# A change to a kernel

A Trainium2 kernel in raw Bass. Each change is traced through the code before it is run; then its result is given, and at the end why.

## The inputs

From the reference program:

~~~python
kernel_name = 'mk_early_fusion_d1_tok_img256_r4_0afba8'
~~~

The reference program's inputs, by name, type and shape:

~~~text
x: float32 [16, 1, 224, 224]
txt: float32 [16, 32, 64]
L0_tok_pe_w: float32 [64, 1, 4, 4]
L0_tok_pe_b: float32 [64]
L0_tok_pe_ng: float32 [64]
L0_tok_pe_nb: float32 [64]
L0_tok_n1g: float32 [2, 64]
L0_tok_n1b: float32 [2, 64]
L0_tok_qkv_w: float32 [2, 192, 64]
L0_tok_qkv_b: float32 [2, 192]
L0_tok_rpb: float32 [2, 169, 8]
L0_tok_proj_w: float32 [2, 64, 64]
L0_tok_proj_b: float32 [2, 64]
L0_tok_n2g: float32 [2, 64]
L0_tok_n2b: float32 [2, 64]
L0_tok_w1: float32 [2, 256, 64]
L0_tok_b1: float32 [2, 256]
L0_tok_w2: float32 [2, 64, 256]
L0_tok_b2: float32 [2, 64]
L0_attn_ln_g: float32 [64]
L0_attn_ln_b: float32 [64]
L0_attn_fwd_w_ih: float32 [192, 64]
L0_attn_fwd_w_hh: float32 [192, 64]
L0_attn_fwd_b_ih: float32 [192]
L0_attn_fwd_b_hh: float32 [192]
L0_attn_rev_w_ih: float32 [192, 64]
L0_attn_rev_w_hh: float32 [192, 64]
L0_attn_rev_b_ih: float32 [192]
L0_attn_rev_b_hh: float32 [192]
L0_attn_gate_w: float32 [64, 128]
L0_attn_gate_b: float32 [64]
L0_attn_out_w: float32 [64, 64]
L0_attn_out_b: float32 [64]
L0_ffn_router_w: float32 [8, 64]
L0_ffn_w1: float32 [8, 64, 64]
L0_ffn_b1: float32 [8, 64]
L0_ffn_w2: float32 [8, 64, 64]
L0_ffn_b2: float32 [8, 64]
~~~

## The kernel

This version passes the check below. Parts that the changes do not touch are left out, as marked.

~~~python
import concourse.bass as bass
from concourse import mybir
from contextlib import ExitStack
F32 = mybir.dt.float32
F16 = mybir.dt.float16
ACT = mybir.ActivationFunctionType
ALU = mybir.AluOpType
AX = mybir.AxisListType
NIMG, HB, C = 16, 8, 64
WS, GRID = 7, 56
SHIFT = WS // 2
NTOK = GRID * GRID
NTXT = 32
S = NTOK + NTXT
NW = GRID // WS
SC = WS * GRID
WT = WS * WS
NH, HD = 8, 8
KP = 64
EPS = 1e-5
LN_EXP = "natural_log_exp_and_others"
# ... lines 22 to 27 left out
def swin(nc, patches, wts, pew, vec, rpb, amask, hmask, consts, tok1, tok2):
    with ExitStack() as ctx:
        def sb(name, shape, dt=F32):
            return ctx.enter_context(nc.sbuf_tensor(name, shape, dt))
        def bank(name):
            return ctx.enter_context(nc.psum_tensor(name, [128, 512], F32))
# ... lines 34 to 39 left out
        ident = sb("ident", [128, 128])
        center = sb("center", [128, 128])
        mean = sb("mean", [128, 128])
        eps = sb("eps", [128, 1])
        rpb_l = sb("rpb_l", [128, 2, NH * WT])
        am = sb("am", [128, 4, NH * WT])
        bias = sb("bias", [128, 2, NH * WT])
        hm = sb("hm", [128, NH])
# ... lines 48 to 50 left out
        sq = [sb(f"sq{u}", [128, SC]) for u in (0, 1)]
        lnv = [sb(f"lnv{u}", [128, SC]) for u in (0, 1)]
        rs = [sb(f"rs{u}", [128, SC]) for u in (0, 1)]
        xn = [sb(f"xn{u}", [128, 512]) for u in (0, 1)]
# ... lines 55 to 59 left out
        R, RP = 4, 6
# ... lines 61 to 71 left out
        T = [bank(f"T{u}") for u in (0, 1)]
# ... lines 73 to 77 left out
        loaded = [sem(f"loaded{u}") for u in (0, 1)]
# ... lines 79 to 84 left out
        centered = {k: sem(f"centered_{k}") for k in "p12"}
        squared = {k: sem(f"squared_{k}") for k in "p12"}
        var_ready = {k: sem(f"var_ready_{k}") for k in "p12"}
        log_ready = {k: sem(f"log_ready_{k}") for k in "p12"}
        rstd_ready = {k: sem(f"rstd_ready_{k}") for k in "p12"}
        normed = {k: sem(f"normed_{k}") for k in "12"}
# ... lines 91 to 93 left out
        scores, biased, max_ready, shifted = sem("scores"), sem("biased"), sem("max_ready"), sem("shifted")
        exps, sum_ready, rcp_ready, probs = sem("exps"), sem("sum_ready"), sem("rcp_ready"), sem("probs")
# ... lines 96 to 98 left out
        up_done, gelu_done, down_done = sem("up_done"), sem("gelu_done"), sem("down_done")
# ... lines 100 to 102 left out
        def steps(eng, body, between=None):
# ... lines 104 to 127 left out
        def _(sp):
# ... lines 129 to 133 left out
            def ends(layer, s, q, u, wraps):
                head = (WS - SHIFT) * GRID
                base = (q * 2 + u) * NTOK
# ... lines 137 to 139 left out
            def body(layer, s, q, wraps):
                n = layer * NS + s * 4 + q
                for u in (0, 1):
                    sp.wait_ge(x_free, n * 2 + u + 1)
                    src, dst = (patches, px[u]) if layer == 0 else (tok1, x[u])
                    for at, c0, c1 in ends(0, s, q, u, False) if layer == 0 else ends(1, s, q, u, wraps):
                        sp.dma_start(dst[:, c0:c1], src[:, bass.ds(at, c1 - c0)]).then_inc(loaded[u], 16)
                for u in (0, 1):
                    sp.wait_ge(x_free, n * 2 + u + 3)
                    out = tok1 if layer == 0 else tok2
                    for at, c0, c1 in ends(layer, s, q, u, wraps):
                        sp.dma_start(out[:, bass.ds(at, c1 - c0)], xo[u][:, c0:c1]).then_inc(stored[u], 16)
# ... lines 152 to 159 left out
        def _(pe):
            mm = nc.tensor.matmul
# ... lines 162 to 181 left out
            def body(layer, s, q, wraps):
                n = layer * NS + s * 4 + q
                m = n * 2
                W = lambda blk: w[:, layer, blk, :]
# ... lines 186 to 250 left out
        def _(act):
            A = nc.scalar.activation
# ... lines 253 to 262 left out
            def body(layer, s, q, wraps):
# ... lines 264 to 313 left out
        def _(pool):
            TT = nc.gpsimd.tensor_tensor
            def body(layer, s, q, wraps):
                n = layer * NS + s * 4 + q
                m = n * 2
                for i in range(16 + PROB_LAG):
                    if i < 16:
                        pool.wait_ge(max_ready, m * 8 + i + 1)
                        TT(s2[i % R][:], s1[i % R][:], mx[i % R][:].unsqueeze(2).broadcast_to([128, NH, WT]),
                           ALU.subtract).then_inc(shifted, 1)
                    if i >= PROB_LAG:
                        j = i - PROB_LAG
                        if j >= RP:
                            pool.wait_ge(transposed, m * 8 + j - RP + 1)
                        pool.wait_ge(rcp_ready, m * 8 + j + 1)
                        TT(pn[j % RP][:, :, 0:WT], ex[j % R][:], rc[j % R][:].unsqueeze(2).broadcast_to([128, NH, WT]),
                           ALU.mult).then_inc(probs, 1)
# ... lines 331 to 333 left out
        def _(dve):
# ... lines 335 to 341 left out
            for l in (0, 1):
                V.tensor_tensor(vf[:, l, 0:3], G[l][:, 0:3], v[:, l * LV + QB:l * LV + VB + 1], ALU.add)
                last = V.tensor_tensor(vf[:, l, 4:8], G[l][:, 4:8], v[:, l * LV + B1:l * LV + B1 + 4], ALU.add)
# ... lines 345 to 358 left out
            def body(layer, s, q, wraps):
# ... lines 360 to 371 left out
                for u in (0, 1):
                    dve.wait_ge(rstd_ready["1"], m + u + 1)
                    for (a, w0, nw, c0, c1), (b, *_) in zip(windowed(G[u][:, 0:SC], layer), windowed(rs[u][:], layer)):
                        last = V.tensor_tensor(window_cols(xn[u], w0, nw, c0, c1), a, b, ALU.mult)
                    last.then_inc(normed["1"], 1)
                def blockdiag(i):
# ... lines 378 to 380 left out
                    V.scalar_tensor_tensor(kbd[i % 2][:], G[u][:, a * WT:(a + 1) * WT].unsqueeze(1).broadcast_to([128, NH, WT]),
                                           vf[:, layer, 1:2], hm[:].unsqueeze(2).broadcast_to([128, NH, WT]),
                                           ALU.add, ALU.mult).then_inc(kbd_ready, 1)
                blockdiag(0)
                for i in range(16 + SUM_LAG):
                    if i < 15:
                        blockdiag(i + 1)
                    if i < 16:
                        dve.wait_ge(scores, m * 8 + i + 1)
                        V.tensor_tensor(s1[i % R][:].rearrange("p h k -> p (h k)"), P[i % 2][:, 0:NH * WT],
                                        bias[:, 1 if i % 8 == NW - 1 else 0, :], ALU.add).then_inc(biased, 1)
                        dve.wait_ge(biased, m * 8 + i + 1)
                        V.tensor_reduce(mx[i % R][:], s1[i % R][:], AX.X, ALU.max).then_inc(max_ready, 1)
                    if i >= SUM_LAG:
                        j = i - SUM_LAG
                        dve.wait_ge(exps, m * 8 + j + 1)
                        V.tensor_reduce(sm[j % R][:], ex[j % R][:], AX.X, ALU.add).then_inc(sum_ready, 1)
                        dve.wait_ge(sum_ready, m * 8 + j + 1)
                        V.reciprocal(rc[j % R][:], sm[j % R][:]).then_inc(rcp_ready, 1)
                for u in (0, 1):
                    dve.wait_ge(proj_biased, m + u + 1)
                    for a, w0, nw, c0, c1 in windowed(x[u][:], layer):
                        last = V.tensor_tensor(a, window_cols(lnv[u], w0, nw, c0, c1), a, ALU.add)
                    last.then_inc(res_added, 1)
                for u in (0, 1):
                    dve.wait_ge(rstd_ready["2"], m + u + 1)
                    V.tensor_tensor(xn[u][:, 0:SC], G[u][:, 0:SC], rs[u][:], ALU.mult).then_inc(normed["2"], 1)
                for u in (0, 1):
                    dve.wait_ge(down_done, m + u + 1)
                    dve.wait_ge(stored[u], n * 32 + 1)
                    V.scalar_tensor_tensor(xo[u][:], O[u][:, 0:SC], col(layer * LV + B2), x[u][:],
                                           ALU.add, ALU.add).then_inc(x_free, 1)
            def between(k):
                dve.wait_ge(x_free, 2 * (NS if k == 0 else NS + 4 * (NW - 1)) + 2)
                for c in (0, 1):
                    last = V.tensor_tensor(bias[:, c, :], rpb_l[:, 1, :], am[:, 2 * k + c, :], ALU.add)
# ... lines 417 to 424 left out
def prepare(nc, consts, tok, txt, xparts, resid):
    Q = 4
    with ExitStack() as ctx:
# ... lines 428 to 431 left out
        center, mean = sb("center", [128, 128]), sb("mean", [128, 128])
        eps = sb("eps", [128, 2])
        each = lambda name, dt=F32: [sb(f"{name}{u}", [128, ROW], dt) for u in range(Q)]
        x, sq, l1, l2, r1, r2, xs, res = (each(k) for k in ("x", "sq", "l1", "l2", "r1", "r2", "xs", "res"))
# ... lines 436 to 439 left out
        loaded = [sem(f"loaded{u}") for u in range(Q)]
        stored = [sem(f"stored{u}") for u in range(Q)]
        centered, squared, var_ready, logs, rstd, hi, full, norm1, done = (
            sem(k) for k in ("centered", "squared", "var_ready", "logs", "rstd", "hi", "full", "norm1", "done"))
# ... lines 444 to 453 left out
        def _(sp):
            sp.dma_start(center[:], consts[1]).then_inc(consts_loaded, 16)
            sp.dma_start(mean[:], consts[2]).then_inc(consts_loaded, 16)
            rows = tok.rearrange("p (b t) -> p b t", b=HB)
            def load(tile, u, nt):
                src = rows[:, :, bass.ds(tile * GRID, nt)] if nt == GRID else txt.rearrange("p (b t) -> p b t", b=HB)
                sp.dma_start(x[u][:, 0:HB * nt].rearrange("p (b t) -> p b t", b=HB), src).then_inc(loaded[u], 16)
            def store(tile, u, nt):
                sp.wait_ge(done, tile + 1)
                at = bass.ds(tile * ROW, HB * nt)
                for dst, t in ((xparts[0], xa[u]), (xparts[1], xb[u]), (resid, res[u])):
                    sp.dma_start(dst[:, at], t[:, 0:HB * nt]).then_inc(stored[u], 16)
# ... lines 466 to 476 left out
            for u in range(Q):
                sp.wait_ge(stored[u], 48 * (GRID // Q + (u == 0)) + 1)
        @block.tensor
        def _(pe):
            pe.wait_ge(consts_loaded, 32)
            def body(n, us, nt):
                m, w = n * Q, HB * nt
                for u in us:
                    pe.wait_ge(loaded[u], 16 * n + 16)
                    nc.tensor.matmul(G[u][:, 0:w], center[:], x[u][:, 0:w], start=True, stop=True).then_inc(centered, 1)
                for u in us:
                    pe.wait_ge(squared, m + u + 1)
                    nc.tensor.matmul(O[u][:, 0:w], mean[:], sq[u][:, 0:w], start=True, stop=True).then_inc(var_ready, 1)
            tiles(pe, body)
        @block.scalar
        def _(act):
            A = nc.scalar.activation
            act.wait_ge(ready, 1)
            act.preload_act_table_set(LN_EXP)
            def body(n, us, nt):
                m, w = n * Q, HB * nt
                for u in us:
                    act.wait_ge(centered, m + u + 1)
                    A(sq[u][:, 0:w], G[u][:, 0:w], ACT.Square).then_inc(squared, 1)
                for u in us:
                    act.wait_ge(var_ready, m + u + 1)
                    A(l1[u][:, 0:w], O[u][:, 0:w], ACT.Ln, bias=eps[:, 0:1])
                    A(l2[u][:, 0:w], O[u][:, 0:w], ACT.Ln, bias=eps[:, 1:2], scale=1.0 + EPS).then_inc(logs, 1)
                    act.wait_ge(logs, m + u + 1)
                    A(r1[u][:, 0:w], l1[u][:, 0:w], ACT.Exp, scale=-0.5)
                    A(r2[u][:, 0:w], l2[u][:, 0:w], ACT.Exp, scale=-0.5).then_inc(rstd, 1)
            tiles(act, body)
        @block.vector
        def _(dve):
# ... lines 511 to 515 left out
            V.memset(res[0][:], 0.0).then_inc(ready, 1)
            dve.wait_ge(ready, 1)
            def body(n, us, nt):
                m = n * Q
                for u in us:
                    dve.wait_ge(rstd, m + u + 1)
                    dve.wait_ge(stored[u], n * 48 + 1)
                    c = by_image(G[u], nt)
                    V.scalar_tensor_tensor(by_token(xa[u], nt), c, HSCALE, by_image(r2[u], nt), ALU.mult, ALU.mult).then_inc(hi, 1)
                    V.scalar_tensor_tensor(by_token(xs[u], nt), c, HSCALE, by_image(r2[u], nt), ALU.mult, ALU.mult).then_inc(full, 1)
                    V.tensor_tensor(by_token(l1[u], nt), c, by_image(r1[u], nt), ALU.mult).then_inc(norm1, 1)
                    dve.wait_ge(full, m + u + 1)
                    V.tensor_tensor(xb[u][:, 0:HB * nt], xs[u][:, 0:HB * nt], xa[u][:, 0:HB * nt], ALU.subtract)
                    dve.wait_ge(norm1, m + u + 1)
                    V.tensor_tensor(by_token(res[u], nt), by_token(l1[u], nt), by_image(x[u], nt), ALU.add).then_inc(done, 1)
            tiles(dve, body)
def gru(nc, consts, wih, whh, gvec, xparts, hist):
    B, T = NIMG, T16
    with ExitStack() as ctx:
# ... lines 535 to 541 left out
        ident = sb("ident", [128, 128])
        ident_s = sb("ident_s", [128, 128], F16)
        bias = sb("bias", [128, 4])
# ... lines 545 to 576 left out
        def _(sp):
            for dst, src in ((wi[:].rearrange("p a b c -> p (a b c)"), wih), (flat(wh[:]), whh), (vecs[:], gvec),
                             (ident[:], consts[0])):
                sp.dma_start(dst, src).then_inc(weights_loaded, 16)
            def load(k, u):
                for p in (0, 1):
                    sp.dma_start(flat(x[:, u, 0, p]), xparts[p][:, bass.ds(k * (T * HB), T * HB)]).then_inc(x_loaded[u], 16)
                    sp.dma_start(flat(x[:, u, 1, p]), xparts[p][:, bass.ds((NBLK - 1 - k) * (T * HB), T * HB)])\
                        .then_inc(x_loaded[u], 16)
            load(0, 0)
            load(1, 1)
            def body(i, first, last):
                for u in (0, 1):
                    k = i * 2 + u
                    sp.wait_ge(h_ready, (k + 1) * T)
                    sp.dma_start(hist[:, bass.ds(k * (T * B), T * B)], flat(h[:, u])).then_inc(h_stored, 16)
                    if not last:
                        load(k + 2, u)
            blocks(sp, body)
            sp.wait_ge(h_stored, 16 * NBLK)
        PROJ = [(g, d, half, w, p) for g in range(3) for d in (0, 1) for half in (0, 1)
                for w, p in ((wi1, 0), (wi2, 0), (wi1, 1))]
        @block.tensor
        def _(pe):
            def mm(dst, a, b, start=False):
                return nc.tensor.matmul(dst, a, b, start=start, stop=True, skip_group_check=True)
# ... lines 603 to 613 left out
            def project(u, i):
                g, d, half, w, p = PROJ[i]
# ... lines 616 to 632 left out
            mm(NX[0][:, 0, :, 0], wh1[:, 2, :], zero[:]).then_inc(nh_ready, 1)
            def body(i, first, last):
                for u in (0, 1):
                    k = i * 2 + u
                    more = not (last and u == 1)
                    for j in range(T):
                        s = k * T + j
                        if more and j == 0:
                            pe.wait_ge(x_loaded[1 - u], (i + 1 + u) * 64)
                            set_biases(1 - u)
                        if more and j > 0:
                            for q in range(3 * (j - 1), min(3 * j, len(PROJ))):
                                project(1 - u, q)
                        if more or j < T - 1:
                            to = (u, j + 1) if j < T - 1 else (1 - u, 0)
                            pe.wait_ge(zh1_ready, s + 1)
                            state(zh1, *to, low=False)
                            pe.wait_ge(zh2_ready, s + 1)
                            state(zh2, *to, low=True)
                            pe.wait_ge(zn1_ready, s + 1)
                            state(zn1, *to, low=False)
                            pe.wait_ge(zn2_ready, s + 1)
                            state(zn2, *to, low=True, last=True)
            blocks(pe, body)
        @block.scalar
        def _(act):
            unscale = 1.0 / (HSCALE * WSCALE)
            def body(i, first, last):
                for u in (0, 1):
                    for j in range(T):
                        s = (i * 2 + u) * T + j
                        act.wait_ge(gates_ready, s + 1)
                        nc.scalar.activation(rz[:, :, :, 1], RZ[u][:, :, j, :], ACT.Sigmoid, scale=unscale).then_inc(rz_ready, 1)
                        act.wait_ge(rz_ready, s + 1)
                        nc.scalar.activation(omz[:], rz[:, 1, :, 1], ACT.Identity, scale=-HSCALE, bias=one_s[:])
                        act.wait_ge(pre_n_ready, s + 1)
                        nc.scalar.activation(n_[:], pre_n[:, :, 1], ACT.Tanh, scale=unscale).then_inc(n_ready, 1)
            blocks(act, body)
        @block.vector
        def _(dve):
# ... lines 673 to 690 left out
            for half in (0, 1):
                r = slice(C * half, C * half + C)
                chain(V.tensor_copy(wi1[r, half], wi_f[r]))
                chain(V.tensor_tensor(wi2[r, half], wi_f[r], wi1[r, half], ALU.subtract))
            chain(V.tensor_copy(wh1[:], wh[:]))
            chain(V.tensor_tensor(wh2[:], wh[:], wh1[:], ALU.subtract))
            for q in (0, 1):
                chain(V.tensor_scalar(bias_f[:, q, :], bias_f[:, q, :], bias[:, q:q + 1], None, ALU.add))
            side = flat(bias_f[:, 2:4]).rearrange("p (c e) -> p c e", e=2)
            for e, q in ((0, 3), (1, 2)):
                chain(V.tensor_scalar(side[:, :, e], side[:, :, e], bias[:, q:q + 1], None, ALU.add))
            chain(V.tensor_copy(bias1[:], bias_f[:]))
            V.tensor_tensor(bias2[:], bias_f[:], bias1[:], ALU.subtract).then_inc(ready, 1)
            def body(i, first, last):
                for u in (0, 1):
                    k = i * 2 + u
                    for j in range(T):
# ... lines 708 to 711 left out
                        V.tensor_tensor_scan(pre_n[:].rearrange("p b e -> p (b e)"), rz[:, 0].rearrange("p b e -> p (b e)"),
                                             NX[u][:, j].rearrange("p b e -> p (b e)"), 0.0, ALU.mult, ALU.add)\
                            .then_inc(pre_n_ready, 1)
                        if not (first and s == 0):
                            dve.wait_ge(h_ready, s)
                        V.tensor_tensor(zh1[:], rz[:, 1, :, 1], before, ALU.mult).then_inc(zh1_ready, 1)
                        V.tensor_tensor(zh[:], rz[:, 1, :, 1], before, ALU.mult).then_inc(zh_ready, 1)
                        dve.wait_ge(zh_ready, s + 1)
                        V.tensor_tensor(zh2[:], zh[:], zh1[:], ALU.subtract).then_inc(zh2_ready, 1)
                        dve.wait_ge(n_ready, s + 1)
                        V.tensor_tensor(zn1[:], n_[:], omz[:], ALU.mult).then_inc(zn1_ready, 1)
                        V.tensor_tensor(zn[:], n_[:], omz[:], ALU.mult).then_inc(zn_ready, 1)
                        dve.wait_ge(zn_ready, s + 1)
                        V.tensor_tensor(zn2[:], zn[:], zn1[:], ALU.subtract).then_inc(zn2_ready, 1)
                        if j == 0 and not first:
                            dve.wait_ge(h_stored, 16 * (k - 1))
                        V.tensor_tensor(h[:, u, j], zn[:], zh[:], ALU.add).then_inc(h_ready, 1)
            blocks(dve, body)
NE = 8
TT = 48
TC = TT * HB
CH = TC // 128
MSTEP = S // TT // 2
MV_OB, MV_GB, MV_B1 = 0, 1, 2
def mixture(nc, consts, gru_w, out_w, router, wexp, b2w, sel_c, mvec, low_c, rank_c, hist, resid, out):
    with ExitStack() as ctx:
        def sb(name, shape, dt=F32):
            return ctx.enter_context(nc.sbuf_tensor("m_" + name, shape, dt))
        def sem(name):
            return ctx.enter_context(nc.semaphore("m_" + name))
        def bank(name):
            return ctx.enter_context(nc.psum_tensor("m_" + name, [128, 512], F32))
        two = lambda name, shape: [sb(f"{name}{u}", shape) for u in (0, 1)]
        ident, center, mean = sb("ident", [128, 128]), sb("center", [128, 128]), sb("mean", [128, 128])
        gw = sb("gw", [128, 3, C])
        ow, rw, we = sb("ow", [128, 128]), sb("rw", [128, 2 * NE]), sb("we", [128, NE, 2, 128])
        bw, sel = sb("bw", [2 * NE, 128]), sb("sel", [2 * NE, NE, 128])
        mv, low, rank_at = sb("mv", [128, 10]), sb("low", [128, NE, NE]), sb("rank_at", [128, NE])
# ... lines 750 to 765 stand in the diff
                 "based routed logits_kept max_ready less_max beat_ready beat_upper ranks_a rank_ready lexp_ready chosen_ready "
# ... lines 767 to 772 stand in the diff
            for dst, src in ((ident[:], consts[0]), (center[:], consts[1]), (mean[:], consts[2]), (flat(gw[:]), gru_w),
                             (ow[:], out_w), (rw[:], router), (we[:].rearrange("p a b c -> p (a b c)"), wexp), (bw[:], b2w),
                             (flat(sel[:]), sel_c), (mv[:], mvec), (flat(low[:]), low_c), (rank_at[:], rank_c)):
                sp.dma_start(dst, src).then_inc(weights_loaded, 16)
            def load(t, u):
                sp.dma_start(flat(fr[u][0:C]), hist[0:C, bass.ds(t * (TT * NIMG), TT * NIMG)]).then_inc(loaded[u], 16)
# ... lines 779 to 890 stand in the diff
            dve.wait_ge(weights_loaded, 12 * 16)
            V.memset(eps[:], EPS).then_inc(stored[0], 1)
            V.memset(lmx[0][:], 0.0).then_inc(stored[1], 1)
            V.tensor_scalar(gw[:, 0, :], gw[:, 0, :], 1.0 / HSCALE, None, ALU.mult)
            V.tensor_scalar(gw[:, 1, :], gw[:, 1, :], 0.5 / HSCALE, None, ALU.mult)
            V.tensor_scalar(gw[:, 2, :], gw[:, 2, :], 1.0 / HSCALE, None, ALU.mult)
            V.tensor_scalar(mv[:, MV_GB:MV_GB + 1], mv[:, MV_GB:MV_GB + 1], 0.5, None, ALU.mult).then_inc(on["done"], 1)
            V.memset(hg[0][:, 0:1], 0.0).then_inc(on["done"], 1)
            dve.wait_ge(on["done"], 2)
# ... lines 900 to 957 stand in the diff
    import numpy as np
    return np.concatenate([a, a], 0)
def _diag(a):
    import numpy as np
    z = np.zeros((2, a.shape[0], 2, a.shape[1]), a.dtype)
    z[0, :, 0], z[1, :, 1] = a, a
    return z.reshape(2 * a.shape[0], 2 * a.shape[1])
def swin_inputs(i):
    import numpy as np
    f = np.float32
    x = _halves(i["x"].reshape(NIMG, GRID, 4, GRID, 4))
    patches = x.transpose(0, 3, 5, 1, 2, 4).reshape(32, HB * NTOK)
    blocks, vecs = [], []
    for l in range(2):
        qkv = i["L0_tok_qkv_w"][l]
        blocks += [_diag(qkv[k * C:(k + 1) * C].T) for k in range(3)] + [_diag(i["L0_tok_proj_w"][l].T)]
        blocks += [_diag(i["L0_tok_w1"][l][c * C:(c + 1) * C].T) for c in range(4)]
        blocks += [_diag(i["L0_tok_w2"][l][:, c * C:(c + 1) * C].T) for c in range(4)]
        vecs += [i["L0_tok_" + k][l] for k in ("n1g", "n1b", "n2g", "n2b")]
        vecs += [i["L0_tok_qkv_b"][l][k * C:(k + 1) * C] for k in range(3)] + [i["L0_tok_proj_b"][l], i["L0_tok_b2"][l]]
        vecs += [i["L0_tok_b1"][l][c * C:(c + 1) * C] for c in range(4)]
    vecs += [i["L0_tok_pe_b"], i["L0_tok_pe_ng"], i["L0_tok_pe_nb"]]
    at = np.arange(WT)
    rel = (at[:, None] // WS - at[None] // WS + WS - 1) * (2 * WS - 1) + at[:, None] % WS - at[None] % WS + WS - 1
    part = lambda at: np.where(at < WS - SHIFT, 0, 1)
    row, col = part(at // WS), part(at % WS)
    differ = [np.zeros((WT, WT), bool), col[:, None] != col[None], row[:, None] != row[None]]
    differ.append(differ[1] | differ[2])
    def rows(t):
        z = np.zeros((2, KP, NH * WT), f)
        z[:, :WT] = t.reshape(WT, -1)
        return z.reshape(128, -1)
    rpb = np.concatenate([rows(i["L0_tok_rpb"][l][rel].transpose(0, 2, 1)) for l in range(2)], 1)
    amask = np.concatenate([rows(np.repeat(np.where(d, f(-100), f(0))[:, None], NH, 1)) for d in differ], 1)
    heads = _dup((np.arange(C)[:, None] // HD == np.arange(NH)[None]).astype(f))
    mean = _diag(np.full((C, C), 1.0 / C, f))
    consts = np.stack([np.eye(128, dtype=f), np.eye(128, dtype=f) - mean, mean])
    return {"patches": patches, "wts": np.concatenate(blocks, 1), "pew": _diag(i["L0_tok_pe_w"].reshape(C, 16).T),
            "vec": _dup(np.stack(vecs, 1)), "rpb": rpb, "amask": amask, "hmask": heads, "consts": consts}
def gru_inputs(i):
    import numpy as np
    f = np.float32
    d2 = ("fwd", "rev")
    wih = np.stack([i[f"L0_attn_{d}_w_ih"].reshape(3, C, C) for d in d2])
    wih = _dup(wih.transpose(3, 0, 1, 2).reshape(C, -1))
    whh = np.zeros((2, C, 3, 2, C), f)
    for n, d in enumerate(d2):
        whh[n, :, :, n] = i[f"L0_attn_{d}_w_hh"].reshape(3, C, C).transpose(2, 0, 1)
    bias = [np.concatenate([i[f"L0_attn_{d}_{b}"][g * C:(g + 1) * C] for d in d2]) for b in ("b_ih", "b_hh") for g in range(3)]
    gvec = np.stack([_dup(i["L0_attn_ln_g"])] + bias + [_dup(i["L0_attn_ln_b"])], 1)
    txt = _halves(i["txt"]).transpose(0, 3, 1, 2).reshape(128, HB * NTXT)
    return {"wih": wih, "whh": whh.reshape(128, -1), "gvec": gvec, "txt": txt}
def mixture_inputs(i):
    import numpy as np
    f = np.float32
    eye, zero = np.eye(C, dtype=f), np.zeros((C, C), f)
    ow = i["L0_attn_out_w"].T
    gru_w = np.concatenate([i["L0_attn_gate_w"].T, np.concatenate([eye, -eye]), np.concatenate([zero, ow])], 1)
    wexp = np.concatenate([_diag(i[k][e]) for e in range(NE) for k in ("L0_ffn_w1", "L0_ffn_w2")], 1)
    sel = np.zeros((2, NE, NE, 2, C), f)
# ... lines 1018 to 1022 left out
    after = (e[None] > e[:, None]).astype(f)
    low = np.repeat(after.reshape(1, -1), 128, 0)
    rank = np.repeat((2 - e).astype(f)[None], 128, 0)
# ... lines 1026 to 1050 left out
~~~

## The check

Each version is built for the chip and then run in the instruction-level simulator with its race detector on. The run must end, and the outputs must be finite and agree with the reference within bounds. A version can fail by a data race, a semaphore race, a deadlock, NaN or inf, wrong values, a read of memory that it has not written, or a refusal by the build. The simulator fills memory that was never written with NaN and refuses most reads of bytes that still belong to an earlier tile. The race detector takes semaphore waits and drains, with what follows from them, as order. Queue order serves between TensorE's matmuls and transposes, except in the row-tile case below; on another engine it does not order a compute instruction's write after an earlier compute instruction's read, whatever the distance. It also counts as data races, when nothing orders them, two engines on one PSUM bank and 32-partition quadrant, reads included; two matmuls from different row tiles of one tiling mode into one bank and quadrant; and two Pool instructions in which different Q7 cores both read or both write the same 16 partitions, the cores being counted from each operand's start partition. A wait on an engine's compute instruction covers its earlier compute instructions. Most reads of SBUF or PSUM bytes last written under another tensor's name are refused, padding included.

## Change 1, to the kernel above

~~~diff
--- before.py
+++ after.py
@@ -750,16 +750,18 @@
         eps = sb("eps", [128, 1])
         fr, rev = two("fr", [128, TT, NIMG]), two("rev", [128, TT, NIMG])
         res, th, p = two("res", [128, TC]), two("th", [128, TC]), two("p", [128, TC])
-        h2, sq, lnv, rs, xn, base = (two(k, [128, TC]) for k in ("h2", "sq", "lnv", "rs", "xn", "base"))
+        h2, sq, lnv, rs = (two(k, [128, TC]) for k in ("h2", "sq", "lnv", "rs"))
+        xn, base = ([two(f"{k}{i}", [128, TC]) for i in (0, 1)] for k in ("xn", "base"))
         G6 = CH * 2
         lg, lx, lexp, rank, chosen, comb = (two(k, [128, G6, NE]) for k in ("lg", "lx", "lexp", "rank", "chosen", "comb"))
         beat = two("beat", [128, G6, NE, NE])
         rk2 = two("rk2", [128, G6, NE])
         lmx, lsum, lrc = (two(k, [128, G6]) for k in ("lmx", "lsum", "lrc"))
-        ct = two("ct", [2 * NE, TC])
+        ct = [two(f"ct{i}", [2 * NE, TC]) for i in (0, 1)]
         hg, hm = two("hg", [128, TC]), two("hm", [128, TC])
         y = two("y", [128, TC])
-        A_, B_, U, W = ([bank(f"{k}{u}") for u in (0, 1)] for k in "ABUW")
+        A_, B_, L, W = (bank(k) for k in "ABLW")
+        U, Y = ([bank(f"{k}{u}") for u in (0, 1)] for k in "UY")
         weights_loaded, scaled, ready = sem("weights_loaded"), sem("scaled"), sem("ready")
         loaded, stored = [sem("loaded0"), sem("loaded1")], [sem("stored0"), sem("stored1")]
         names = ("aligned gate_done tanh_done gated mixed summed centered squared var_ready log_ready rstd_ready normed "
@@ -767,6 +769,15 @@
                  "kept_exp sum_ready rcp_ready comb_ready comb_t comb_kept up_done spread gelu_done weighted down_done done").split()
         on = {k: sem(k) for k in names}
         block = ctx.enter_context(nc.Block())
+        SLOTS, LATER = 2 * NE + 2, 6
+        def pairs(eng, body, front):
+            for i in range(SLOTS):
+                front(0, 0, i)
+            with eng.Fori(0, (MSTEP - 1) // 2) as k:
+                for par in (0, 1):
+                    n = 2 * k + par
+                    body(n, par, lambda i: front(n + 1, 1 - par, i))
+            body(MSTEP - 1, 0, lambda i: None)
         @block.sync
         def _(sp):
             flat = lambda t: t.rearrange("p a b -> p (a b)")
@@ -779,112 +790,134 @@
                 sp.dma_start(flat(rev[u][C:128]), hist[C:128, bass.ds((2 * MSTEP - 1 - t) * (TT * NIMG), TT * NIMG)])\
                     .then_inc(loaded[u], 16)
                 sp.dma_start(res[u][:], resid[:, bass.ds(t * TC, TC)]).then_inc(loaded[u], 16)
-            def body(n, last):
-                for u in (0, 1):
-                    t = n * 2 + u
-                    sp.wait_ge(on["summed"], t + 1)
-                    if not last:
-                        load(t + 2, u)
+            def reload(n):
+                for u in (0, 1):
+                    sp.wait_ge(on["summed"], n * 2 + u + 1)
+                    load(n * 2 + 2 + u, u)
+            def store(n):
                 for u in (0, 1):
                     t = n * 2 + u
                     sp.wait_ge(on["done"], t + 3)
                     sp.dma_start(out[:, bass.ds(t * TC, TC)], y[u][:]).then_inc(stored[u], 16)
             load(0, 0)
             load(1, 1)
-            with sp.Fori(0, MSTEP - 1) as n:
-                body(n, False)
-            body(MSTEP - 1, True)
+            reload(0)
+            with sp.Fori(0, MSTEP - 2) as n:
+                reload(n + 1)
+                store(n)
+            store(MSTEP - 2)
+            store(MSTEP - 1)
             for u in (0, 1):
                 sp.wait_ge(stored[u], 16 * MSTEP + 1)
         @block.gpsimd
         def _(pool):
-            with pool.Fori(0, MSTEP) as n:
-                m = n * 2
-                for u in (0, 1):
-                    pool.wait_ge(on["normed"], m + u + 1)
-                    nc.gpsimd.tensor_tensor(base[u][:], h2[u][:], xn[u][:], ALU.add).then_inc(on["based"], 1)
+            def front(n, par, i):
+                for u in (0, 1):
+                    if i - LATER * u == 5:
+                        pool.wait_ge(on["normed"], n * 2 + u + 1)
+                        nc.gpsimd.tensor_tensor(base[par][u][:], h2[u][:], xn[par][u][:], ALU.add).then_inc(on["based"], 1)
+            def body(n, par, ahead):
+                for i in range(SLOTS):
+                    ahead(i)
+            pairs(pool, body, front)
         @block.tensor
         def _(pe):
             def mm(dst, a, b, start=True, stop=True, **k):
                 return nc.tensor.matmul(dst, a, b, start=start, stop=stop, **k)
             pe.wait_ge(ready, 1)
-            with pe.Fori(0, MSTEP) as n:
+            def front(n, par, i):
+                for u in (0, 1):
+                    t, k = n * 2 + u, i - LATER * u
+                    if k == 0:
+                        pe.wait_ge(loaded[u], n * 48 + 48)
+                        pe.wait_ge(on["aligned"], t + 1)
+                        if not (isinstance(t, int) and t == 0):
+                            pe.wait_ge(on["normed"], t)
+                        for w, bk in ((0, A_), (1, B_)):
+                            for half in (0, 1):
+                                last = mm(bk[C * half:C * half + C, 0:TC], gw[:, w, :], fr[u][:, :, HB * half:HB * half + HB])
+                        last.then_inc(on["gate_done"], 1)
+                    if k == 1:
+                        pe.wait_ge(on["gated"], t + 1)
+                        for half in (0, 1):
+                            mm(A_[C * half:C * half + C, 0:TC], gw[:, 2, :], fr[u][:, :, HB * half:HB * half + HB])
+                        mm(A_[:, 0:TC], ow[:], p[u][:], start=False, skip_group_check=True).then_inc(on["mixed"], 1)
+                    if k == 2:
+                        pe.wait_ge(on["summed"], t + 1)
+                        mm(B_[:, 0:TC], center[:], h2[u][:]).then_inc(on["centered"], 1)
+                    if k == 3:
+                        pe.wait_ge(on["squared"], t + 1)
+                        mm(A_[:, 0:TC], mean[:], sq[u][:]).then_inc(on["var_ready"], 1)
+                    if k == 5:
+                        pe.wait_ge(on["normed"], t + 1)
+                        if not (isinstance(t, int) and t == 0):
+                            pe.wait_ge(on["comb_kept"], t)
+                        for c in range(CH):
+                            last = mm(L[:, 2 * NE * c:2 * NE * (c + 1)], xn[par][u][:, 128 * c:128 * (c + 1)], rw[:])
+                        last.then_inc(on["routed"], 1)
+                    if k == 10:
+                        pe.wait_ge(on["comb_ready"], t + 1)
+                        for c in range(CH):
+                            last = nc.tensor.transpose(L[0:2 * NE, 128 * c:128 * (c + 1)],
+                                                       comb[u][:, 2 * c:2 * c + 2, :].rearrange("p a b -> p (a b)"), ident[:])
+                        last.then_inc(on["comb_t"], 1)
+            def body(n, par, ahead):
                 m = n * 2
-                pe.wait_ge(on["done"], m + 2)
-                for u in (0, 1):
-                    pe.wait_ge(loaded[u], n * 48 + 48)
-                    pe.wait_ge(on["aligned"], m + u + 1)
-                    for i, bk in ((0, A_[u]), (1, B_[u])):
-                        for half in (0, 1):
-                            last = mm(bk[C * half:C * half + C, 0:TC], gw[:, i, :], fr[u][:, :, HB * half:HB * half + HB])
-                    last.then_inc(on["gate_done"], 1)
-                for u in (0, 1):
-                    for half in (0, 1):
-                        mm(U[u][C * half:C * half + C, 0:TC], gw[:, 2, :], fr[u][:, :, HB * half:HB * half + HB])
-                    pe.wait_ge(on["gated"], m + u + 1)
-                    mm(U[u][:, 0:TC], ow[:], p[u][:], start=False, skip_group_check=True).then_inc(on["mixed"], 1)
-                for u in (0, 1):
-                    pe.wait_ge(on["summed"], m + u + 1)
-                    mm(A_[u][:, 0:TC], center[:], h2[u][:]).then_inc(on["centered"], 1)
-                for u in (0, 1):
-                    pe.wait_ge(on["squared"], m + u + 1)
-                    mm(B_[u][:, 0:TC], mean[:], sq[u][:]).then_inc(on["var_ready"], 1)
-                for u in (0, 1):
-                    pe.wait_ge(on["normed"], m + u + 1)
-                    for c in range(CH):
-                        last = mm(A_[u][:, 2 * NE * c:2 * NE * (c + 1)], xn[u][:, 128 * c:128 * (c + 1)], rw[:])
-                    last.then_inc(on["routed"], 1)
-                for u in (0, 1):
-                    pe.wait_ge(on["comb_ready"], m + u + 1)
-                    for c in range(CH):
-                        last = nc.tensor.transpose(A_[u][0:2 * NE, 128 * c:128 * (c + 1)],
-                                                   comb[u][:, 2 * c:2 * c + 2, :].rearrange("p a b -> p (a b)"), ident[:])
-                    last.then_inc(on["comb_t"], 1)
-                for i in range(2 * NE + 2):
+                for i in range(SLOTS):
                     if i >= 2:
                         e, u = (i - 2) // 2, i % 2
                         pe.wait_ge(on["weighted"], m * NE + i - 2 + 1)
-                        last = mm(B_[u][:, 0:TC], we[:, e, 1, :], hm[u][:], start=False, stop=e == NE - 1)
+                        last = mm(Y[u][:, 0:TC], we[:, e, 1, :], hm[u][:], start=False, stop=e == NE - 1)
                         if e == NE - 1:
                             last.then_inc(on["down_done"], 1)
                     if i < 2 * NE:
                         e, u = i // 2, i % 2
+                        mm(U[u][:, 0:TC], we[:, e, 0, :], xn[par][u][:]).then_inc(on["up_done"], 1)
                         if e == 0:
                             pe.wait_ge(on["comb_kept"], m + u + 1)
-                            mm(B_[u][:, 0:TC], bw[:], ct[u][:], stop=False)
-                        mm(U[u][:, 0:TC], we[:, e, 0, :], xn[u][:]).then_inc(on["up_done"], 1)
-                        mm(W[u][:, 0:TC], sel[:, e, :], ct[u][:]).then_inc(on["spread"], 1)
+                            pe.wait_ge(on["done"], m + u + 1)
+                            mm(Y[u][:, 0:TC], bw[:], ct[par][u][:], stop=False)
+                        if i >= 1:
+                            pe.wait_ge(on["weighted"], m * NE + i)
+                        mm(W[:, 0:TC], sel[:, e, :], ct[par][u][:]).then_inc(on["spread"], 1)
+                    ahead(i)
+            pairs(pe, body, front)
         @block.scalar
         def _(act):
             A = nc.scalar.activation
             act.wait_ge(ready, 1)
-            with act.Fori(0, MSTEP) as n:
-                m = n * 2
-                for u in (0, 1):
-                    act.wait_ge(loaded[u], n * 48 + 48)
-                    A(fr[u][C:128], rev[u][C:128, ::-1, :], ACT.Copy).then_inc(on["aligned"], 1)
-                for u in (0, 1):
-                    act.wait_ge(on["gate_done"], m + u + 1)
-                    A(th[u][:], A_[u][:, 0:TC], ACT.Tanh, scale=0.5, bias=mv[:, MV_GB:MV_GB + 1]).then_inc(on["tanh_done"], 1)
-                act.preload_act_table_set(LN_EXP)
-                for u in (0, 1):
-                    act.wait_ge(on["centered"], m + u + 1)
-                    A(sq[u][:], A_[u][:, 0:TC], ACT.Square).then_inc(on["squared"], 1)
-                for u in (0, 1):
-                    act.wait_ge(on["var_ready"], m + u + 1)
-                    A(lnv[u][:], B_[u][:, 0:TC], ACT.Ln, bias=eps[:]).then_inc(on["log_ready"], 1)
-                    act.wait_ge(on["log_ready"], m + u + 1)
-                    A(rs[u][:], lnv[u][:], ACT.Exp, scale=-0.5).then_inc(on["rstd_ready"], 1)
-                for u in (0, 1):
-                    act.wait_ge(on["less_max"], m + u + 1)
-                    A(lexp[u][:], lx[u][:], ACT.Exp).then_inc(on["lexp_ready"], 1)
-                for u in (0, 1):
-                    act.wait_ge(on["comb_t"], m + u + 1)
-                    A(ct[u][:], A_[u][0:2 * NE, 0:TC], ACT.Copy).then_inc(on["comb_kept"], 1)
-                for i in range(2 * NE):
-                    e, u = i // 2, i % 2
-                    act.wait_ge(on["up_done"], m * NE + i + 1)
-                    A(hg[u][:], U[u][:, 0:TC], ACT.Gelu, bias=mv[:, MV_B1 + e:MV_B1 + e + 1]).then_inc(on["gelu_done"], 1)
+            def front(n, par, i):
+                for u in (0, 1):
+                    t, k = n * 2 + u, i - LATER * u
+                    if k == 0:
+                        act.wait_ge(loaded[u], n * 48 + 48)
+                        A(fr[u][C:128], rev[u][C:128, ::-1, :], ACT.Copy).then_inc(on["aligned"], 1)
+                    if k == 1:
+                        act.wait_ge(on["gate_done"], t + 1)
+                        A(th[u][:], A_[:, 0:TC], ACT.Tanh, scale=0.5, bias=mv[:, MV_GB:MV_GB + 1]).then_inc(on["tanh_done"], 1)
+                    if k == 3:
+                        act.wait_ge(on["centered"], t + 1)
+                        A(sq[u][:], B_[:, 0:TC], ACT.Square).then_inc(on["squared"], 1)
+                    if k == 4:
+                        act.wait_ge(on["var_ready"], t + 1)
+                        act.preload_act_table_set(LN_EXP)
+                        A(lnv[u][:], A_[:, 0:TC], ACT.Ln, bias=eps[:]).then_inc(on["log_ready"], 1)
+                        act.wait_ge(on["log_ready"], t + 1)
+                        A(rs[u][:], lnv[u][:], ACT.Exp, scale=-0.5).then_inc(on["rstd_ready"], 1)
+                    if k == 7:
+                        act.wait_ge(on["less_max"], t + 1)
+                        A(lexp[u][:], lx[u][:], ACT.Exp).then_inc(on["lexp_ready"], 1)
+                    if k == 11:
+                        act.wait_ge(on["comb_t"], t + 1)
+                        A(ct[par][u][:], L[0:2 * NE, 0:TC], ACT.Copy).then_inc(on["comb_kept"], 1)
+            def body(n, par, ahead):
+                for i in range(SLOTS):
+                    ahead(i)
+                    if i < 2 * NE:
+                        e, u = i // 2, i % 2
+                        act.wait_ge(on["up_done"], n * (2 * NE) + i + 1)
+                        A(hg[u][:], U[u][:, 0:TC], ACT.Gelu, bias=mv[:, MV_B1 + e:MV_B1 + e + 1]).then_inc(on["gelu_done"], 1)
+            pairs(act, body, front)
         @block.vector
         def _(dve):
             V = nc.vector
@@ -900,58 +933,66 @@
             V.memset(hg[1][:, 0:1], 0.0).then_inc(ready, 1)
             dve.wait_ge(ready, 1)
             bc = lambda t: t.unsqueeze(2).broadcast_to([128, G6, NE])
-            with dve.Fori(0, MSTEP) as n:
-                m = n * 2
-                for u in (0, 1):
-                    dve.wait_ge(on["tanh_done"], m + u + 1)
-                    V.scalar_tensor_tensor(p[u][:], th[u][:], 1.0, B_[u][:, 0:TC], ALU.add, ALU.mult).then_inc(on["gated"], 1)
-                for u in (0, 1):
-                    dve.wait_ge(on["mixed"], m + u + 1)
-                    V.scalar_tensor_tensor(h2[u][:], U[u][:, 0:TC], mv[:, MV_OB:MV_OB + 1], res[u][:], ALU.add, ALU.add)\
-                        .then_inc(on["summed"], 1)
-                for u in (0, 1):
-                    dve.wait_ge(on["rstd_ready"], m + u + 1)
-                    V.tensor_tensor(xn[u][:], A_[u][:, 0:TC], rs[u][:], ALU.mult).then_inc(on["normed"], 1)
-                for u in (0, 1):
-                    dve.wait_ge(on["routed"], m + u + 1)
-                    V.tensor_copy(lg[u][:].rearrange("p a b -> p (a b)"), A_[u][:, 0:G6 * NE]).then_inc(on["logits_kept"], 1)
-                    dve.wait_ge(on["logits_kept"], m + u + 1)
-                    V.tensor_reduce(lmx[u][:], lg[u][:], AX.X, ALU.max).then_inc(on["max_ready"], 1)
-                    V.tensor_tensor(beat[u][:], lg[u][:].unsqueeze(2).broadcast_to([128, G6, NE, NE]),
-                                    lg[u][:].unsqueeze(3).broadcast_to([128, G6, NE, NE]), ALU.is_gt).then_inc(on["beat_ready"], 1)
-                    dve.wait_ge(on["max_ready"], m + u + 1)
-                    V.tensor_tensor(lx[u][:], lg[u][:], bc(lmx[u][:]), ALU.subtract).then_inc(on["less_max"], 1)
-                    dve.wait_ge(on["beat_ready"], m + u + 1)
-                    V.tensor_tensor(beat[u][:], beat[u][:], low[:].unsqueeze(1).broadcast_to([128, G6, NE, NE]), ALU.mult)\
-                        .then_inc(on["beat_upper"], 1)
-                    dve.wait_ge(on["beat_upper"], m + u + 1)
-                    V.tensor_reduce(rank[u][:], beat[u][:], AX.X, ALU.add)
-                    V.tensor_reduce(rk2[u][:], beat[u][:].rearrange("p g e j -> p g j e"), AX.X, ALU.add).then_inc(on["ranks_a"], 1)
-                    dve.wait_ge(on["ranks_a"], m + u + 1)
-                    V.tensor_tensor(rank[u][:], rank[u][:], rk2[u][:], ALU.subtract).then_inc(on["rank_ready"], 1)
-                    dve.wait_ge(on["rank_ready"], m + u + 1)
-                    V.tensor_tensor(chosen[u][:], rank[u][:], rank_at[:].unsqueeze(1).broadcast_to([128, G6, NE]), ALU.is_lt)\
-                        .then_inc(on["chosen_ready"], 1)
-                for u in (0, 1):
-                    dve.wait_ge(on["lexp_ready"], m + u + 1)
-                    dve.wait_ge(on["chosen_ready"], m + u + 1)
-                    V.tensor_tensor(lexp[u][:], lexp[u][:], chosen[u][:], ALU.mult).then_inc(on["kept_exp"], 1)
-                    dve.wait_ge(on["kept_exp"], m + u + 1)
-                    V.tensor_reduce(lsum[u][:], lexp[u][:], AX.X, ALU.add).then_inc(on["sum_ready"], 1)
-                    dve.wait_ge(on["sum_ready"], m + u + 1)
-                    V.reciprocal(lrc[u][:], lsum[u][:]).then_inc(on["rcp_ready"], 1)
-                    dve.wait_ge(on["rcp_ready"], m + u + 1)
-                    V.tensor_tensor(comb[u][:], lexp[u][:], bc(lrc[u][:]), ALU.mult).then_inc(on["comb_ready"], 1)
-                for i in range(2 * NE):
-                    u = i % 2
-                    dve.wait_ge(on["spread"], m * NE + i + 1)
-                    dve.wait_ge(on["gelu_done"], m * NE + i + 1)
-                    V.tensor_tensor(hm[u][:], hg[u][:], W[u][:, 0:TC], ALU.mult).then_inc(on["weighted"], 1)
-                for u in (0, 1):
-                    dve.wait_ge(on["down_done"], m + u + 1)
-                    dve.wait_ge(on["based"], m + u + 1)
+            def front(n, par, i):
+                for u in (0, 1):
+                    t, k = n * 2 + u, i - LATER * u
+                    if k == 1:
+                        dve.wait_ge(on["tanh_done"], t + 1)
+                        V.scalar_tensor_tensor(p[u][:], th[u][:], 1.0, B_[:, 0:TC], ALU.add, ALU.mult).then_inc(on["gated"], 1)
+                    if k == 2:
+                        dve.wait_ge(on["mixed"], t + 1)
+                        V.scalar_tensor_tensor(h2[u][:], A_[:, 0:TC], mv[:, MV_OB:MV_OB + 1], res[u][:], ALU.add, ALU.add)\
+                            .then_inc(on["summed"], 1)
+                    if k == 4:
+                        dve.wait_ge(on["rstd_ready"], t + 1)
+                        V.tensor_tensor(xn[par][u][:], B_[:, 0:TC], rs[u][:], ALU.mult).then_inc(on["normed"], 1)
+                    if k == 6:
+                        dve.wait_ge(on["routed"], t + 1)
+                        V.tensor_copy(lg[u][:].rearrange("p a b -> p (a b)"), L[:, 0:G6 * NE]).then_inc(on["logits_kept"], 1)
+                        dve.wait_ge(on["logits_kept"], t + 1)
+                        V.tensor_reduce(lmx[u][:], lg[u][:], AX.X, ALU.max).then_inc(on["max_ready"], 1)
+                        dve.wait_ge(on["max_ready"], t + 1)
+                        V.tensor_tensor(lx[u][:], lg[u][:], bc(lmx[u][:]), ALU.subtract).then_inc(on["less_max"], 1)
+                    if k == 7:
+                        V.tensor_tensor(beat[u][:], lg[u][:].unsqueeze(2).broadcast_to([128, G6, NE, NE]),
+                                        lg[u][:].unsqueeze(3).broadcast_to([128, G6, NE, NE]), ALU.is_gt).then_inc(on["beat_ready"], 1)
+                        dve.wait_ge(on["beat_ready"], t + 1)
+                        V.tensor_tensor(beat[u][:], beat[u][:], low[:].unsqueeze(1).broadcast_to([128, G6, NE, NE]), ALU.mult)\
+                            .then_inc(on["beat_upper"], 1)
+                    if k == 8:
+                        dve.wait_ge(on["beat_upper"], t + 1)
+                        V.tensor_reduce(rank[u][:], beat[u][:], AX.X, ALU.add)
+                        V.tensor_reduce(rk2[u][:], beat[u][:].rearrange("p g e j -> p g j e"), AX.X, ALU.add).then_inc(on["ranks_a"], 1)
+                        dve.wait_ge(on["ranks_a"], t + 1)
+                        V.tensor_tensor(rank[u][:], rank[u][:], rk2[u][:], ALU.subtract).then_inc(on["rank_ready"], 1)
+                        dve.wait_ge(on["rank_ready"], t + 1)
+                        V.tensor_tensor(chosen[u][:], rank[u][:], rank_at[:].unsqueeze(1).broadcast_to([128, G6, NE]), ALU.is_lt)\
+                            .then_inc(on["chosen_ready"], 1)
+                    if k == 9:
+                        dve.wait_ge(on["lexp_ready"], t + 1)
+                        dve.wait_ge(on["chosen_ready"], t + 1)
+                        V.tensor_tensor(lexp[u][:], lexp[u][:], chosen[u][:], ALU.mult).then_inc(on["kept_exp"], 1)
+                        dve.wait_ge(on["kept_exp"], t + 1)
+                        V.tensor_reduce(lsum[u][:], lexp[u][:], AX.X, ALU.add).then_inc(on["sum_ready"], 1)
+                        dve.wait_ge(on["sum_ready"], t + 1)
+                        V.reciprocal(lrc[u][:], lsum[u][:]).then_inc(on["rcp_ready"], 1)
+                        dve.wait_ge(on["rcp_ready"], t + 1)
+                        V.tensor_tensor(comb[u][:], lexp[u][:], bc(lrc[u][:]), ALU.mult).then_inc(on["comb_ready"], 1)
+            def body(n, par, ahead):
+                for i in range(SLOTS):
+                    ahead(i)
+                    if i < 2 * NE:
+                        u = i % 2
+                        dve.wait_ge(on["spread"], n * (2 * NE) + i + 1)
+                        dve.wait_ge(on["gelu_done"], n * (2 * NE) + i + 1)
+                        V.tensor_tensor(hm[u][:], hg[u][:], W[:, 0:TC], ALU.mult).then_inc(on["weighted"], 1)
+                for u in (0, 1):
+                    t = n * 2 + u
+                    dve.wait_ge(on["down_done"], t + 1)
+                    dve.wait_ge(on["based"], t + 1)
                     dve.wait_ge(stored[u], n * 16 + 1)
-                    V.tensor_tensor(y[u][:], B_[u][:, 0:TC], base[u][:], ALU.add).then_inc(on["done"], 1)
+                    V.tensor_tensor(y[u][:], Y[u][:, 0:TC], base[par][u][:], ALU.add).then_inc(on["done"], 1)
+            pairs(dve, body, front)
 def _halves(a):
     return a.reshape((2, HB) + a.shape[1:])
 def _dup(a):
~~~

### Trace

1. Hunks in order.
 - Buffers: `xn`, `base` and `ct` become `[par][u]`. `h2`, `sq`, `lnv`, `rs` stay `[u]`. Banks are now A_, B_, L, W single and U, Y doubled.
 - `pairs`: new driver, with `SLOTS` = 18 and `LATER` = 6.
 - sync: `reload` and `store` are split, with a new order.
 - gpsimd: `based` moves into `front` at k=5.
 - tensor: `front` holds k=0,1,2,3,5,10; `body` holds up, down and spread.
 - scalar: `front` holds k=0,1,3,4,7,11; `body` holds gelu.
 - vector: `front` holds k=1,2,4,6..9; `body` holds `weighted`, then the y sum.

2. Space and names. PSUM has 4 + 2 + 2 = 8 banks of 2 KiB, which is all eight. SBUF grows by 4·1536 for `xn`/`base` and 2·1536 for `ct`, 9 KiB. The visible mixture tensors stay around 100 KiB, under 208 KiB. The names are `xn00`, `ct10` and so on, with none repeated. Every new L, W or Y access is by TensorE, ScalarE or VectorE, and Pool touches only SBUF. Legal.

3. Loop counts. S = 3168 and MSTEP = 33. `Fori(0, 16)` gives n = 0..31 with par = n mod 2, then `body(32, 0)`. Fronts are run for 0, then n+1 = 1..32 with `1 - par`, which matches the parity. The last slot, i=17, gives u=1 k=11, so every stage is reached.

4. Sync. `reload(0)` loads step 1, and the loop n=0..30 runs `reload(1..31)`, loading steps 2..32. Stores are 0..30, then 31 and 32. The final wait 16·33+1 matches the one increment given to each `stored` by the memsets. `reload(n+1)` waits for `summed` of step n+1, produced in body n before its y. Body n's y needs `store(n-1)`, already issued after `reload(n)`. No cycle here. `fr`, `rev` and `res` of t are all read before `summed` t.

5. Could banks A_ and B_ collide? Gate writes both; tanh reads A_; `gated` follows tanh and reads B_. PE waits on `gated` before writing A_ and on `summed` before writing B_. It waits on `squared` before writing A_ again. The next t waits `on["normed"], t`, which follows Ln of A_ and the read of B_. The `start=False` matmul adds after both half writes, which set the bits of all four quadrants. Closed.

6. Bank L: routed waits `comb_kept` ≥ t, so the copy of t-1 is finished. The transpose waits `comb_ready`, which follows the VectorE copy of L. The routing groups are single matmuls in disjoint columns, so cleared bits cost nothing. Closed.

7. U, W, Y. At slot i PE waits `weighted` ≥ 16n+i-1 for down, and 16n+i before spread. W item i-1 is read by then. U[u] of item i-2 was read by the gelu before `weighted` i-2, waited on before up i. At slot 17 PE waits 16n+16, covering the next step's slots 0 and 1. Y[u] at t waits `done` ≥ t+1. `done` starts at 2, so t+1 means the y of t-2 is complete. Good. `hm` of i-2 is read by the down issued before spread i, which VectorE awaits.

8. Can slot order deadlock? VectorE and ScalarE run `ahead(i)` before body item i, while PE runs its body first. PE slot i waits on VectorE item i-1. That item needs PE's slot i-1 up/spread and the others' `ahead(i-1)`. PE k=1 waits `gated` from VectorE `ahead(i)`, which needs tanh in ScalarE `ahead(i)` and the gate of PE slot i-1. Stages k=2, 3, 5 and 10 also lean on the same slot's ahead or an earlier slot. ScalarE at i=11 (u=0, k=11) needs PE slot 10; PE at i=11 (u=1, k=5) needs that copy. No cycle.

9. Doubled buffers under overlap. `ct[1-par]` is rewritten after `comb_t`, a PE increment that covers body n-1's earlier matmuls. `xn[1-par]` for n+1 was last read by body n-1: `weighted` reached 16, through gelu and `up_done`. Pool's read of it is covered by the `based` wait at that body's end. `base[par]` is rewritten two steps on, after a `normed` issued following the y that read it. All closed.

10. Single `h2[u]`: who reads it, and what frees it? The readers are PE `center` (k=2) and Pool: `tensor_tensor(base[par][u][:], h2[u][:], xn[par][u][:], ALU.add).then_inc(on["based"], 1)`, after `normed` ≥ t+1. The writer is VectorE k=2, `V.scalar_tensor_tensor(h2[u][:], A_[:, 0:TC], ...)`, after `on["mixed"], t + 1`.
 Only one line waits on `based`: `dve.wait_ge(on["based"], t + 1)` before y, at the end of `body`. First trips: front(0) makes Pool read h2[0] for t=0 and raise `based` to 1. VectorE then enters body(0), and at i=2 runs front(1) k=2, writing h2[0] for t=2. The first `based` wait stands after all 18 slots of body(0), later than this write.
 Middle trip n=5: h2[0] for t=12 is written in body 5, i=2. The last `based` wait was at body 4's end, ≥ 10, covering t=9. Pool's read for t=10 raises it to 11, which nobody has awaited.

11. Indirect order for that pair? `mixed` t=2 follows `gated`, `gate_done`, `loaded`, `aligned` and `normed`. `loaded` follows `summed`. Pool increments nothing but `based`, so no chain leaves its read. `normed` orders VectorE before Pool, the wrong direction. In the old code the y of step n waited `based` before step n+1 wrote `h2`; `xn` and `base` were doubled but `h2` was not. The write after the read on another engine is unordered. In time Pool probably finishes long before, so values would likely be right, but between these two engines the detector counts order only by waits and drains, with what follows from them.

12. Other reused single buffers. `sq` is freed by `var_ready`, `rs` by `normed` through the next PE gate, `p` by `mixed`, and `lexp` by VectorE's next `less_max`. `comb` is freed by the next `routed`, issued after its transposes. `hg` is freed by `weighted` i-2 before up i. All closed.

13. Weighing: no build, deadlock or space fault is visible. One fault is present on every schedule: VectorE's write of `h2[0]` in front(1), with Pool's `based` read of front(0) unordered before it. The forecast is a data race on SBUF `h2`, first at step 1.

Verdict before the run: it fails with a data race (chance of passing: 4 in 100).

### Result

The version failed with a data race.

~~~text
RaceCondition: Single-core race (core 0)
WRITE(m_h20) without proper synchronization with prior op READ(m_h20) which is Pool instruction #2085, but this WRITE is only synchronized with Pool instructions through #2084.
Prior Instruction I-8308 :  PL TensorTensor wait:S[m_normed]>=1 out=[dt.float32@m_base00_set:[[384, 128], [1, 384]]] in=[dt.float32@m_h20_set:[[384, 128], [1, 384]], dt.float32@m_xn00_set:[[384, 128], [1, 384]]] op=AluOpType.add  update:S[m_based]++1
Current Instruction I-9244 : DVE TensorScalarPtr wait:S[m_mixed]>=R[DVE_tmp_9234] out=[dt.float32@m_h20_set:[[384, 128], [1, 384]]] in=[dt.float32@m_A_set:[[512, 128], [1, 384]], dt.float32@m_mv_set:[[10, 128], [1, 1]], dt.float32@m_res0_set:[[384, 128], [1, 384]]] op0=AluOpType.add reverse0=False op1=AluOpType.add reverse1=False apply_transpose=False is_tensor_scalar_addr=False is_scalar_tensor_tensor=True is_tensor_tensor_scan=False negate_second_output=False  update:S[m_summed]++1
~~~

## Trying a fix

Steps 10 and 11 already found this fault: the message's Pool read of `m_h20` with `wait:S[m_normed]>=1` belongs to t=0, and the VectorE write waiting on `m_mixed` is k=2 for t=2. That write needs `based` ≥ t-1, which counts the read of t-2 on the same `h2[u]`.

~~~diff
--- before.py
+++ after.py
@@ -942,4 +942,6 @@
                     if k == 2:
                         dve.wait_ge(on["mixed"], t + 1)
+                        if not (isinstance(t, int) and t < 2):
+                            dve.wait_ge(on["based"], t - 1)
                         V.scalar_tensor_tensor(h2[u][:], A_[:, 0:TC], mv[:, MV_OB:MV_OB + 1], res[u][:], ALU.add, ALU.add)\
                             .then_inc(on["summed"], 1)
~~~

Pool raises `based` to t-1 with its read for t-2, so each later write of `h2[u]` is ordered behind it. The first two tiles need no wait and skip it. Pool needs only `normed` ≥ t-1, which VectorE raised one step earlier, so no cycle appears. No space is added. The remaining risk is a second race hidden by the first one; recounting the other single buffers and the banks shows none. Chance of passing: 88 in 100.

The patched version passed the check.

The run confirms that a wait on `based` before the `h2[u]` write removes the reported race, and that no second fault lay behind it in the simulator; the patched version was not run on a chip. It cures the fault: the count t-1 covers exactly the read of t-2, without asking for the newer read of t-1. The run-ahead and the doubled buffers stay, and no other printed place needs the same mend.

## Why change 1 failed

The rule is the check's: only semaphore waits and drains, with what follows from them, order a write after another engine's earlier read. Before the change the wait `dve.wait_ge(on["based"], m + u + 1)` at the end of a step stood ahead of the next step's write of the single `h2`.

The Trainium skill's overview calls unsynchronised concurrent access a real hazard. On a chip the long chain between the two makes an overlap unlikely, but nothing forbids it (not run).

The trace in hindsight. Step 10 decided it: "The first `based` wait stands after all 18 slots of body(0)". Its n=5 figures recount correctly: the last wait is 10, Pool's t=10 read makes 11, and the write is t=12. Step 11 rightly found no indirect chain.

One number is off, without effect. Step 2 says "around 100 KiB"; the printed mixture tensors add up to 83,356 bytes, about 81 KiB. The growth of 9 KiB is right.

The patched version passed with no change but the guarded wait. That supports the closings on banks, the other single buffers and slot order in steps 5 to 9 and 12, in the simulator.

To carry over. When a stage is moved a step ahead and some of its buffers are doubled, list every reader on another engine of each buffer left single, and find a wait before the next write that orders it after that read, either on the reader's own semaphore or through a chain of waits that starts from the read or from something ordered after it; a wait that used to protect it may now stand after the write.
